# A change to a kernel

A Trainium2 kernel in raw Bass. Each change is traced through the code before it is run; then its result is given, and at the end why.

## The inputs

From the reference program:

~~~python
kernel_name = 'mk_dlrm_tower_d1_rec_r8_147a77'
~~~

The reference program's inputs, by name, type and shape:

~~~text
dense_ctx: float32 [512, 16]
ids: int32 [512, 16]
tbl_0: float32 [1250, 256]
tbl_1: float32 [1250, 256]
tbl_2: float32 [12500, 256]
tbl_3: float32 [1000, 256]
tbl_4: float32 [12500, 256]
tbl_5: float32 [1250, 256]
tbl_6: float32 [12500, 256]
tbl_7: float32 [1000, 256]
tbl_8: float32 [1250, 256]
tbl_9: float32 [1250, 256]
tbl_10: float32 [1250, 256]
tbl_11: float32 [12500, 256]
tbl_12: float32 [12500, 256]
tbl_13: float32 [1250, 256]
tbl_14: float32 [12500, 256]
tbl_15: float32 [12500, 256]
W_top1: float32 [64, 512]
b_top1: float32 [512]
W_top2: float32 [512, 256]
b_top2: float32 [256]
W_top3: float32 [256, 1]
L0_rec_Ws: float32 [3, 16, 256]
L0_rec_bs: float32 [3, 16]
~~~

## The kernel

This version passes the check below. Parts that the changes do not touch are left out, as marked.

~~~python
from contextlib import ExitStack
import numpy as np
import concourse.bass as bass
from concourse import mybir
# ... lines 5 to 10 stand in the diff
GB = P // F
NT = 4
# ... lines 13 to 18 stand in the diff
HB = UB // NQ
HC = P
CB = 2
SB = NQ * CB
NJ = 4
TR = P // NJ
PAIRS = F * (F - 1) // 2
COLS = PAIRS + F
YC = CB * COLS
NS = NU + 1
H1, H2 = 512, 256
HC1, HC2 = H1 // P, H2 // P
ROWS = 96
KROWS = ROWS + F
VOCAB = [1250, 1250, 12500, 1000, 12500, 1250, 12500, 1000, 1250, 1250, 1250, 12500, 12500, 1250,
         12500, 12500]
# ... lines 35 to 72 stand in the diff
    with ctx:
        def sb(name, shape, dt=F32):
            return ctx.enter_context(nc.sbuf_tensor(name, shape, dt))
        def pb(name, shape):
            return ctx.enter_context(nc.psum_tensor(name, shape, F32))
        def sem(name):
            return ctx.enter_context(nc.semaphore(name))
        ids_sb = sb("ids_sb", [P, B // GB], I32)
        vocab_sb = sb("vocab_sb", [P, 3])
        idf = sb("idf", [P, B // GB])
        idw = sb("idw", [P, B // GB])
        idx = sb("idx", [P, B // GB], I32)
        X = sb("X", [P, NV, NT, E])
        XT = sb("XT", [P, NV, NQ, NC, HC])
        PR = sb("PR", [P, 2, NQ, NC, GB, COLS])
# ... lines 88 to 95 stand in the diff
        sel_sb = sb("sel_sb", [P, 2 * NJ, TR])
        w0_sb = sb("w0_sb", [P, NC, TR])
        w1l_sb = sb("w1l_sb", [P, NC, TR])
        w2l_sb = sb("w2l_sb", [P, NC, TR])
        b0row_sb = sb("b0row_sb", [1, TR])
        minus_half = sb("minus_half", [1, CB * F])
        bias_sb = sb("bias_sb", [P, 3])
        floor_sb = sb("floor_sb", [P, 3])
        lifted_sb = sb("lifted_sb", [P, 3])
        bias2 = sb("bias2", [P, 1])
        w1_sb = sb("w1_sb", [KROWS, H1])
        b1_sb = sb("b1_sb", [P, HC1])
        w2_sb = sb("w2_sb", [P, HC1, H2])
# ... lines 109 to 123 stand in the diff
        ident_in = sem("ident_in")
        bias_in = sem("bias_in")
        spread_in = sem("spread_in")
        consts_in = sem("consts_in")
        weights_in = sem("weights_in")
        dense_in = sem("dense_in")
        index_ready = sem("index_ready")
        dve_step = sem("dve_step")
        bias2_ready = sem("bias2_ready")
        minus_half_ready = sem("minus_half_ready")
        gathered = [[sem(f"gathered{v}{q}") for q in range(NQ)] for v in range(NV)]
        transposed = sem("transposed")
        xt_ready = sem("xt_ready")
        squared = sem("squared")
        dve_products = sem("dve_products")
        pool_products = sem("pool_products")
        u_ready = sem("u_ready")
        u_read = sem("u_read")
        y_ready = sem("y_ready")
        z0_ready = sem("z0_ready")
        mask_ready = sem("mask_ready")
        zx_ready = sem("zx_ready")
        zb_ready = sem("zb_ready")
# ... lines 147 to 155 stand in the diff
                eng.wait_ge(s, value)
        def halves_filled(n):
            return NQ * (n + 1)
        def dve_done(n, h=NQ - 1):
            return NU + h if isinstance(n, int) and n == NU - 1 else n + 1
# ... lines 161 to 212 stand in the diff
            sp.dma_start(ids_sb[:], ids).then_inc(ids_in, 16)
            sp.dma_start(ident_sb[:], ident).then_inc(ident_in, 16)
            sp.dma_start(bias_sb[:], bias).then_inc(bias_in, 16)
            for tile, src in ((w1l_sb, w1l), (w2l_sb, w2l), (w0_sb, w0), (mask_g_sb, mask_g),
                              (b0row_sb, b0row)):
                sp.dma_start(tile[:], src).then_inc(consts_in, 16)
            sp.wait_ge(xt_ready, 1)
            sp.dma_start(spread_sb[:], spread).then_inc(spread_in, 16)
            sp.wait_ge(xt_ready, 2 * NQ)
            for tile, src in ((sel_sb, sel), (w1_sb, w1), (b1_sb, b1), (w2_sb, w2), (b2_sb, b2),
# ... lines 223 to 230 stand in the diff
            h, f0, f1 = rect
            first = FIRST_PAIR[h]
            pr = pr[:, :, first:first + F // 2 * h].rearrange("q n (k f g) -> q n k f g", f=h, g=h)
            if (f0, f1) == (0, h):
                pr = pr.rearrange("q n k f g -> q n k (f g)")
# ... lines 236 to 251 left out
        def _(pool):
            def gather(n):
                wait(pool, transposed, halves_filled(n - NV))
                for g in range(NT):
# ... lines 256 to 259 left out
                    ).then_inc(gathered[n % NV][g // 2], 16)
# ... lines 261 to 265 left out
            for n in range(1, NU):
                wait(pool, y_ready, 2 * (n - 1))
                for qs in ([[0], [1]] if n == NU - 1 else [[0, 1]]):
                    pool.wait_ge(xt_ready, NQ * n + qs[-1] + 1)
                    pr, _, x = views(n, qs)
# ... lines 271 to 276 stand in the diff
                act.wait_ge(transposed, NQ * n + qs[-1] + 1)
                wait(act, dve_products, dve_done(n - NV))
                wait(act, pool_products, pool_done(n - NV))
                wait(act, u_ready, n - NV + 1)
                _, t, x = views(n, qs)
                act.activation(x, t, ACT.Copy).then_inc(xt_ready, len(qs))
            def square(n):
                wait(act, y_ready, 2 * (n - 1))
                act.wait_ge(xt_ready, halves_filled(n))
                pr, _, x = views(n, (0, 1))
                act.activation(pr[:, :, PAIRS:COLS], x.rearrange("q (n f) -> q n f", f=F), ACT.Square,
                               scale=ROOT_HALF).then_inc(squared, 1)
            def read_u(n):
                act.wait_ge(u_ready, n + 1)
                at = n * P
                act.activation(U[:, at:at + 3 * P].rearrange("q (k w) -> q k w", k=2)[:, :, 0:SB * F],
                               YD[:, 0:P].rearrange("q (k w) -> q k w", k=2), ACT.Copy)\
                    .then_inc(u_read, 1)
            def sum_y(n, h):
                act.wait_ge(y_ready, 2 * n + h + 1)
                for b in range(CB):
                    y = Y[:, h, b * COLS:(b + 1) * COLS]
                    k = CB * h + b
# ... lines 300 to 367 stand in the diff
            def link(ins):
                chain[0] += 1
                ins.then_inc(dve_step, 1)
                dve.wait_ge(dve_step, chain[0])
            dve.wait_ge(ids_in, 16)
            dve.wait_ge(vocab_in, 16)
            for cols in (slice(0, NT), slice(NT, B // GB)):
                link(dve.tensor_scalar(idw[:, cols], ids_sb[:, cols], 0.0, vocab_sb[:, 0:1], ALU.is_lt,
                                       ALU.mult))
                link(dve.scalar_tensor_tensor(out=idf[:, cols], in0=idw[:, cols],
                                              scalar=vocab_sb[:, 1:2], in1=ids_sb[:, cols],
                                              op0=ALU.add, op1=ALU.add))
                dve.tensor_scalar(idx[:, cols], idf[:, cols], vocab_sb[:, 1:2], vocab_sb[:, 2:3],
                                  ALU.max, ALU.min).then_inc(index_ready, 1)
            dve.memset(minus_half[:], -0.5).then_inc(minus_half_ready, 1)
            link(dve.memset(zz[:, 0, SB:2 * SB], 0.0))
            dve.wait_ge(bias_in, 16)
            dve.tensor_scalar(bias2[:], bias_sb[:, 0:1], 2.0, None, ALU.mult)\
# ... lines 386 to 400 stand in the diff
                    zx[:, b0:b1, :],
                    zz[:, s, b0:b1].rearrange("q (b x) -> q b x", x=1).broadcast_to([P, nb, F]),
# ... lines 403 to 429 stand in the diff
            for n in range(NU):
                wait(dve, y_ready, 2 * (n - 1))
                left = [(8, pool_rows(n), 8)] if pool_rows(n) < 8 else []
                if n == 0:
                    for q in range(NQ):
                        dve.wait_ge(xt_ready, q + 1)
                        for rect in [(4, 0, 4)] + left + [(2, 0, 2), (1, 0, 1)]:
                            last = products(n, [q], rect)
                    last.then_inc(dve_products, 1)
                elif n < NU - 1:
                    dve.wait_ge(xt_ready, halves_filled(n))
                    for rect in left:
                        products(n, [0, 1], rect)
                    if n == 2:
                        dve.wait_ge(mask_ready, 1)
                    if n >= 2:
# ... lines 446 to 488 stand in the diff
                wait(pe, xt_ready, halves_filled(n - 2))
                wait(pe, dve_products, dve_done(n - 2))
                for h in range(NQ):
                    pe.wait_ge(gathered[v][h], 32 * r + 32)
                    for c in range(NC):
                        last = pe.transpose(
                            T[:, v, h, c, :],
                            X[:, v, 2 * h:2 * h + 2, :].rearrange("q g (e c) -> q c (g e)", c=NC)
                            [:, c, :], ident_sb[:])
                    last.then_inc(transposed, 1)
            def layer_u(n, v):
                pe.wait_ge(xt_ready, halves_filled(n))
                wait(pe, u_read, n)
                for l, w in enumerate((w1l_sb, w2l_sb)):
                    for c in range(NC):
                        for j in range(NJ):
                            last = pe.matmul(
                                YD[TR * j:TR * j + TR, SB * F * l:SB * F * (l + 1)], w[:, c, :],
# ... lines 507 to 521 stand in the diff
                pe.wait_ge(squared, n + 1)
                wait(pe, z0_ready, 2 * (n - 1) + h + 1)
                for c in range(NC):
                    for j in range(NJ):
                        pe.matmul(
                            Y[TR * j:TR * j + TR, h, 0:YC], w0_sb[:, c, :],
                            PR[:, v, h, c, CB * j:CB * (j + 1), :].rearrange("q b s -> q (b s)"),
                            start=c == 0, stop=False)
                for j in range(NJ):
                    out_d = Y[TR * j:TR * j + TR, h, 0:YC].rearrange("q (b s) -> q b s", b=CB)
                    last = pe.matmul(out_d[:, :, PAIRS:COLS], b0row_sb[:],
                                     minus_half[:].rearrange("q (b f) -> q b f", b=CB),
                                     start=False, stop=True)
                last.then_inc(y_ready, 1)
            def spread_rows(s):
                b0, b1 = stage_blocks(s) if isinstance(s, int) else (0, 2 * SB)
# ... lines 538 to 592 stand in the diff
            transpose(1, 1, 0)
            def step(n, v, r):
                first = n if isinstance(n, int) else LOOP[0]
                if first >= 1:
                    contract(n - 1, 1 - v, 0)
# ... lines 598 to 649 stand in the diff
    p = np.arange(P)
    first = np.concatenate([[0], np.cumsum(VOCAB)[:-1]])
    vocab = np.stack([np.tile(v, GB) for v in (np.array(VOCAB), first, first + np.array(VOCAB) - 1)],
                     axis=1).astype(f32)
    def stationary(l):
        w = np.zeros((2, EH, NC, 2, F), f32)
        for h in range(2):
            w[h, :, :, h, :] = a["L0_rec_Ws"][l].T.reshape(EH, NC, F)
# ... lines 658 to 666 left out
    return {
# ... lines 668 to 675 left out
        "bias": np.stack([np.tile(b, P // F) for b in bs], axis=1),
# ... lines 677 to 696 left out
~~~

## The check

Each version is built for the chip and then run in the instruction-level simulator with its race detector on. The run must end, and the outputs must be finite and agree with the reference within bounds. A version can fail by a data race, a semaphore race, a deadlock, NaN or inf, wrong values, a read of memory that it has not written, or a refusal by the build. The simulator fills memory that was never written with NaN and refuses most reads of bytes that still belong to an earlier tile.

## Change 1, to the kernel above

~~~diff
--- before.py
+++ after.py
@@ -5,6 +5,7 @@
 F32 = mybir.dt.float32
 I32 = mybir.dt.int32
 ACT = mybir.ActivationFunctionType
+AX = mybir.AxisListType
 ALU = mybir.AluOpType
 B, F, E = 512, 16, 256
 P = 128
@@ -13,6 +14,7 @@
 UB = NT * GB
 NU = B // UB
 NV = 2
+NPR = 3
 EH = 64
 NC = E // EH
 NQ = 2
@@ -35,38 +37,21 @@
 FIRST_PAIR = {8: 0, 4: 64, 2: 96, 1: 112}
 ROOT_HALF = float(np.sqrt(np.float32(0.5)))
 POOL_ROWS = {0: 0, NU - 2: 6, NU - 1: 6}
-TAIL_SHARE = {(NU - 2, 0): 2, (NU - 1, 0): 2, (NU, 1): 2}
-LOOP = range(3, 11)
-CHUNKS = [(0, 6), (6, 12), (12, 16)]
-SELECT, HIDDEN1, HIDDEN2, OUTPUT = range(4)
-FIRST_PIECE = (0, 1, 1 + HC1, 1 + HC1 + HC2)
-DVE_PIECES = [(1, HIDDEN1, 0), (1, HIDDEN1, 1), (2, HIDDEN1, 1), (2, HIDDEN1, 3), (2, HIDDEN2, 1)]
-SLOT = 192
-MLP_STEPS = {
-    11: [(0, SELECT, 0)],
-    12: [(0, HIDDEN1, 0), (0, HIDDEN1, 1)],
-    13: [(0, HIDDEN1, 2), (0, HIDDEN1, 3)],
-    14: [(0, HIDDEN2, 0), (0, HIDDEN2, 1)],
-    15: [(0, OUTPUT, 0), (1, SELECT, 0)],
-}
+STAGES = [(s, l) for s in range(NU + 1) for l in range(2) if 0 <= s - l < NU]
+ACT_SHARE = {(NU - 2, 0): 2, (NU - 1, 0): 3, (NU, 1): 2, (NU - 3, 1): 0, (NU - 2, 1): 2}
+FOLDS = [(NU - 3, 1), (NU - 2, 1)]
+DVE_SUMS = [(NU - 2, 0), (NU - 1, 0), (NU, 1)]
+ACT_SUMS = STAGES[:STAGES.index((NU - 4, 1))] + [
+    (NU - 3, 0), (NU - 4, 1), (NU - 2, 0), (NU - 2, 1), (NU - 1, 0), (NU - 1, 1), (NU, 1)]
+CHUNKS = [(0, 2), (2, 4), (4, 6), (6, 8), (8, 10), (10, 12), (12, 16)]
+LAST = len(CHUNKS) - 1
+FIRST = 5
+PW = 2 * UB
+LOOP = range(FIRST + 2, NU - 1)
 def pool_rows(n):
     return POOL_ROWS.get(n, 4)
-def psum_done(piece):
-    _, phase, c = piece
-    return FIRST_PIECE[phase] + c + 1
-def sbuf_done(piece):
-    k, phase, c = piece
-    of = [(k, p, q) for p, n in enumerate((1, HC1, HC2, 1)) for q in range(n)]
-    return sum((q in DVE_PIECES) == (piece in DVE_PIECES) for q in of[:of.index(piece) + 1])
-def halves_of(s):
-    return [l for l in range(2) if 0 <= s - l < NU]
-def halves_before(s):
-    return sum(len(halves_of(k)) for k in range(s))
-def act_share(s, l):
-    return TAIL_SHARE.get((s, l), SB)
-STAGES = [(s, l) for s in range(NS) for l in halves_of(s)]
-ACT_SUMS = STAGES[:-4] + [(NU - 1, 0), (NU - 2, 1), (NU - 1, 1), (NU, 1)]
-OUTERS = STAGES
+def act_share(half):
+    return ACT_SHARE.get(half, SB)
 def build(nc, table, ids, vocab, ident, mask_g, spread, sel, w0, w1l, w2l, b0row, bias,
           w1, b1, w2, b2, w3, dense, out):
     ctx = ExitStack()
@@ -88,8 +73,9 @@
         U = sb("U", [P, (NS + 2) * 2 * SB * F])
         zz = sb("zz", [P, NS + 1, 2 * SB])
         z2 = sb("z2", [P, NU, SB])
+        pair = sb("pair", [P, 3, 2, SB])
         zx = sb("zx", [P, 2 * SB, F])
-        prod = sb("prod", [P, 2, 2 * SB, F, F])
+        prod = sb("prod", [P, NPR, 2 * SB, F, F])
         ident_sb = sb("ident_sb", [P, P])
         mask_g_sb = sb("mask_g_sb", [P, F])
         spread_sb = sb("spread_sb", [P, P])
@@ -109,15 +95,14 @@
         b2_sb = sb("b2_sb", [P, HC2])
         w3_sb = sb("w3_sb", [P, HC2])
         H = sb("H", [KROWS, B])
-        h1 = sb("h1", [P, HC1, B])
-        h2 = sb("h2", [P, HC2, B])
+        h1 = sb("h1", [P, 3, HC1, P])
+        h2 = sb("h2", [P, 3, HC2, P])
         y_sb = sb("y_sb", [1, B])
         T = pb("T", [P, 2, NQ, NC, HC])
         Y = pb("Y", [P, 2, 512])
         YD = pb("YD", [P, 512])
         ZB = pb("ZB", [P, 512])
         zb = ZB[:, 0:2 * SB * F].rearrange("q (b g) -> q b g", g=F)
-        zb_last = Y[:, 0, 0:2 * SB * F].rearrange("q (b g) -> q b g", g=F)
         mask_g_ps = ZB[:, P:P + F]
         ids_in = sem("ids_in")
         vocab_in = sem("vocab_in")
@@ -147,9 +132,20 @@
         prod_ready = sem("prod_ready")
         act_summed = sem("act_summed")
         dve_summed = sem("dve_summed")
-        mlp_psum = [sem(f"mlp_psum{k}") for k in range(len(CHUNKS))]
-        mlp_sbuf = [sem(f"mlp_sbuf{k}") for k in range(len(CHUNKS))]
-        mlp_dve = [sem(f"mlp_dve{k}") for k in range(len(CHUNKS))]
+        pool_step = sem("pool_step")
+        folded = sem("folded")
+        fold_summed = sem("fold_summed")
+        paired = sem("paired")
+        selected = sem("selected")
+        hidden1 = sem("hidden1")
+        hidden2 = sem("hidden2")
+        output = sem("output")
+        h_ready = sem("h_ready")
+        h1_ready = sem("h1_ready")
+        h1_dve = sem("h1_dve")
+        h2_ready = sem("h2_ready")
+        h2_dve = sem("h2_dve")
+        y_done = sem("y_done")
         stored = sem("stored")
         def wait(eng, s, value):
             if not isinstance(value, int) or value > 0:
@@ -161,52 +157,70 @@
         def pool_done(n, h=NQ - 1):
             return NU - 1 + h if isinstance(n, int) and n == NU - 1 else n
         def stage_blocks(s):
-            ls = halves_of(s)
-            return SB * ls[0], SB * (ls[-1] + 1)
-        def outer_done(s, l):
-            return OUTERS.index((s, l)) + 1
-        def act_done(s, l):
-            return ACT_SUMS.index((s, l)) + 1
-        def dve_sums_done(s, l):
-            return sum(act_share(*k) < SB for k in STAGES[:STAGES.index((s, l)) + 1])
-        def stage_zb(s):
-            return zb_last if s == NU else zb
+            return (SB if s == NU else 0), (SB if s == 0 else 2 * SB)
+        def outer_done(half):
+            return STAGES.index(half) + 1
+        def wait_sums(eng, half):
+            if half in ACT_SUMS:
+                eng.wait_ge(act_summed, ACT_SUMS.index(half) + 1)
+            if half in DVE_SUMS:
+                eng.wait_ge(dve_summed, DVE_SUMS.index(half) + 1)
+            if half in FOLDS:
+                eng.wait_ge(fold_summed, FOLDS.index(half) + 1)
+        def sum_to(half):
+            s, l = half
+            return zz[:, s + 1, SB:2 * SB] if l == 0 else z2[:, s - 1, :]
+        def sums_of(n0, n1):
+            return zz[:, n0:n1, 0:SB], zz[:, n0 + 1:n1 + 1, SB:2 * SB], z2[:, n0:n1, :]
         def stage_u(s):
             return U[:, s * P:(s + 1) * P].rearrange("q (b f) -> q b f", f=F)
         def samples(k):
             return slice(CHUNKS[k][0] * UB, CHUNKS[k][1] * UB)
+        def width(k):
+            return (CHUNKS[k][1] - CHUNKS[k][0]) * UB
         T_bank = [[T[:, p, q, :, :].rearrange("q c n -> q (c n)") for q in range(NQ)]
                   for p in range(2)]
-        def piece_psum(piece):
-            k, phase, c = piece
-            w = samples(k).stop - samples(k).start
-            slots = [YD[:, P + SLOT * i:P + SLOT * i + w] for i in range(2)]
-            if k == 0 or (k, phase) == (1, SELECT):
-                tile = slots[[q for q in MLP_STEPS.values() if piece in q][0].index(piece)]
-            elif k == 1:
-                tile = {HIDDEN1: T_bank[0][c // 2][:, w * (c % 2):w * (c % 2 + 1)],
-                        HIDDEN2: T_bank[1][c % 2][:, 0:w],
-                        OUTPUT: slots[1]}[phase]
+        def in_flow(k):
+            return k < LAST - 1
+        def selected_psum(k):
+            return YD[0:ROWS, P:P + width(k)]
+        def hidden1_psum(k, c):
+            w = width(k)
+            if in_flow(k):
+                return YD[:, P + w * c:P + w * (c + 1)]
+            if k < LAST:
+                return T_bank[0][c // 2][:, w * (c % 2):w * (c % 2 + 1)]
+            return (Y[:, 0, 0:w], Y[:, 1, 0:w], T_bank[0][0][:, 0:w], T_bank[0][1][:, 0:w])[c]
+        def hidden2_psum(k, c):
+            w = width(k)
+            return YD[:, P + w * (c + 1):P + w * (c + 2)] if in_flow(k) else T_bank[1][c][:, 0:w]
+        def bank_done(k, c, n):
+            return n if in_flow(k) else c // 2 * 2 + 2 if (k, n) == (LAST - 1, HC1) else c + 1
+        def output_psum(k):
+            w = width(k)
+            return Y[0:1, 0, 0:w] if k == LAST else YD[0:1, 3 * P:3 * P + w]
+        def h1_of(k, c):
+            return h1[:, 0 if in_flow(k) else k - LAST + 2, c, 0:width(k)]
+        def h2_of(k, c):
+            return h2[:, 0 if in_flow(k) else k - LAST + 2, c, 0:width(k)]
+        def dve_h1(k, c):
+            return k == LAST and c % 2 == 1
+        def dve_h2(k, c):
+            return k == LAST and c == 1
+        def wait_h1(eng, k, c):
+            if dve_h1(k, c):
+                eng.wait_ge(h1_dve, sum(dve_h1(m, d) for m in range(k + 1) for d in range(HC1)
+                                        if (m, d) <= (k, c)))
             else:
-                tile = {SELECT: slots[0],
-                        HIDDEN1: (Y[:, 0, 0:w], Y[:, 1, 0:w], T_bank[0][0][:, 0:w],
-                                  T_bank[0][1][:, 0:w])[c],
-                        HIDDEN2: T_bank[1][c % 2][:, 0:w],
-                        OUTPUT: Y[:, 0, 0:w]}[phase]
-            return tile[0:ROWS, :] if phase == SELECT else tile[0:1, :] if phase == OUTPUT else tile
-        def bank_done(piece):
-            k, phase, c = piece
-            return (k, phase, c // 2 * 2 + 1) if (k, phase) == (1, HIDDEN1) else piece
-        def wait_sbuf(eng, piece):
-            eng.wait_ge((mlp_dve if piece in DVE_PIECES else mlp_sbuf)[piece[0]], sbuf_done(piece))
-        def piece_sbuf(piece):
-            k, phase, c = piece
-            if phase in (SELECT, OUTPUT):
-                return H[0:ROWS, samples(k)] if phase == SELECT else y_sb[:, samples(k)]
-            return (h1 if phase == HIDDEN1 else h2)[:, c, samples(k)]
-        def piece_bias(piece):
-            _, phase, c = piece
-            return (b1_sb if phase == HIDDEN1 else b2_sb)[:, c:c + 1]
+                eng.wait_ge(h1_ready, sum(not dve_h1(m, d) for m in range(k + 1) for d in range(HC1)
+                                          if (m, d) <= (k, c)))
+        def wait_h2(eng, k, c):
+            if dve_h2(k, c):
+                eng.wait_ge(h2_dve, sum(dve_h2(m, d) for m in range(k + 1) for d in range(HC2)
+                                        if (m, d) <= (k, c)))
+            else:
+                eng.wait_ge(h2_ready, sum(not dve_h2(m, d) for m in range(k + 1) for d in range(HC2)
+                                          if (m, d) <= (k, c)))
         block = ctx.enter_context(nc.Block())
         @block.sync
         def _(sp):
@@ -223,8 +237,13 @@
                               (w3_sb, w3)):
                 sp.dma_start(tile[:], src).then_inc(weights_in, 16)
             sp.dma_start(H[ROWS:KROWS, :], dense).then_inc(dense_in, 16)
-            for k in range(len(CHUNKS)):
-                wait_sbuf(sp, (k, OUTPUT, 0))
+            for k in range(LAST - 1):
+                sp.wait_ge(z0_ready, 2 * CHUNKS[k][1])
+                wait_sums(sp, (CHUNKS[k][1], 1))
+                wait(sp, selected, k)
+                for l, src in enumerate(sums_of(*CHUNKS[k])):
+                    sp.dma_start(pair[:, l, :, :], src).then_inc(paired, 16)
+            sp.wait_ge(y_done, len(CHUNKS))
             sp.dma_start(out, y_sb[:]).then_inc(stored, 16)
             sp.wait_ge(stored, 16)
         def multiply(eng, pr, x0, x1, rect):
@@ -271,6 +290,22 @@
                     multiply(nc.gpsimd, pr, x, x, (8, 0, pool_rows(n))).then_inc(pool_products, 1)
                 if n < NU - 2:
                     gather(n + 2)
+            pool.wait_ge(bias_in, 16)
+            step = 0
+            for s, l in FOLDS:
+                pool.wait_ge(prod_ready, outer_done((s, l)))
+                q = prod[:, s % NPR, SB * l + act_share((s, l)):SB * (l + 1), :, :]\
+                    .rearrange("q b f g -> q b (f g)")
+                pool.tensor_scalar(q, q, bias_sb[:, l + 1:l + 2], 0.0, ALU.add, ALU.max)\
+                    .then_inc(pool_step, 1)
+                step += 1
+                pool.wait_ge(pool_step, step)
+                pool.tensor_tensor(q[:, :, 0:P], q[:, :, 0:P], q[:, :, P:2 * P], ALU.add)\
+                    .then_inc(pool_step, 1)
+                step += 1
+                pool.wait_ge(pool_step, step)
+                pool.tensor_tensor(q[:, :, 0:P // 2], q[:, :, 0:P // 2], q[:, :, P // 2:P], ALU.add)\
+                    .then_inc(folded, 1)
         @block.scalar
         def _(act):
             def fill(n, qs=(0, 1)):
@@ -300,68 +335,98 @@
                     last = act.activation(y, y, ACT.Relu, bias=bias2[:], scale=2.0,
                                           accum_out=zz[:, n, k:k + 1])
                 last.then_inc(z0_ready, 1)
-            def sum_prod(s, l, blocks=None):
-                act.wait_ge(prod_ready, outer_done(s, l))
-                for b in blocks or range(act_share(s, l)):
-                    q = prod[:, s % 2, SB * l + b, :, :]
-                    to = zz[:, s + 1, SB + b:SB + b + 1] if l == 0 else z2[:, s - 1, b:b + 1]
-                    last = act.activation(q, q, ACT.Relu, bias=bias_sb[:, l + 1:l + 2], accum_out=to)
-                if b == act_share(s, l) - 1:
+            def sum_prod(half, part=None):
+                s, l = half
+                mine = range(act_share(half))
+                act.wait_ge(prod_ready, outer_done(half))
+                for b in part or mine:
+                    q = prod[:, s % NPR, SB * l + b, :, :]
+                    last = act.activation(q, q, ACT.Relu, bias=bias_sb[:, l + 1:l + 2],
+                                          accum_out=sum_to(half)[:, b:b + 1])
+                if b == mine[-1]:
                     last.then_inc(act_summed, 1)
-            def evacuate(piece):
-                k, phase, c = piece
-                act.wait_ge(mlp_psum[k], psum_done(bank_done(piece)))
-                if phase in (SELECT, OUTPUT):
-                    ins = act.activation(piece_sbuf(piece), piece_psum(piece), ACT.Copy)
+            def read_selected(k):
+                act.wait_ge(selected, k + 1)
+                act.activation(H[0:ROWS, samples(k)], selected_psum(k), ACT.Copy).then_inc(h_ready, 1)
+            def read_hidden1(k, c):
+                act.wait_ge(hidden1, HC1 * k + bank_done(k, c, HC1))
+                act.activation(h1_of(k, c), hidden1_psum(k, c), ACT.Relu, bias=b1_sb[:, c:c + 1])\
+                    .then_inc(h1_ready, 1)
+            def read_hidden2(k, c):
+                act.wait_ge(hidden2, HC2 * k + bank_done(k, c, HC2))
+                act.activation(h2_of(k, c), hidden2_psum(k, c), ACT.Relu, bias=b2_sb[:, c:c + 1])\
+                    .then_inc(h2_ready, 1)
+            def read_output(k):
+                act.wait_ge(output, k + 1)
+                act.activation(y_sb[:, samples(k)], output_psum(k), ACT.Copy).then_inc(y_done, 1)
+            def read_tower(n):
+                k = (n - FIRST) // 2
+                if (n - FIRST) % 2 == 0:
+                    if 0 <= k - 1:
+                        for c in range(HC2):
+                            read_hidden2(k - 1, c)
+                    if 0 <= k and in_flow(k):
+                        read_selected(k)
                 else:
-                    ins = act.activation(piece_sbuf(piece), piece_psum(piece), ACT.Relu,
-                                         bias=piece_bias(piece))
-                ins.then_inc(mlp_sbuf[k], 1)
+                    if 0 <= k and in_flow(k):
+                        for c in range(HC1):
+                            read_hidden1(k, c)
+                    if 0 <= k - 1:
+                        read_output(k - 1)
             act.dma_start(vocab_sb[:], vocab).then_inc(vocab_in, 16)
             fill(0, (0,))
             fill(0, (1,))
             act.wait_ge(bias_in, 16)
             act.wait_ge(bias2_ready, 1)
-            for n in range(NU):
+            for n in range(NU - 1):
                 if n == 0:
                     fill(1)
                 if n >= 1:
                     read_u(n - 1)
-                if n == 12:
+                if n == FIRST + 2:
                     act.wait_ge(weights_in, 16 * 6)
-                for piece in MLP_STEPS.get(n - 1, []):
-                    evacuate(piece)
+                read_tower(n - 1)
                 if n >= 1:
                     sum_y(n - 1, 0)
                 square(n)
+                if n == 1:
+                    fill(2)
                 if n >= 1:
                     sum_y(n - 1, 1)
-                if 1 <= n < NU - 1:
+                if n >= 2:
                     fill(n + 1)
-                if n >= 2:
-                    for l in halves_of(n - 2):
-                        sum_prod(n - 2, l)
+                for half in STAGES:
+                    if half[0] == n - 2 and half != (NU - 4, 1):
+                        sum_prod(half)
+            square(NU - 1)
+            read_u(NU - 2)
+            read_tower(NU - 2)
+            sum_y(NU - 2, 0)
+            sum_prod((NU - 3, 0))
+            sum_y(NU - 2, 1)
+            sum_prod((NU - 4, 1))
+            read_tower(NU - 1)
+            sum_y(NU - 1, 0)
+            sum_prod((NU - 2, 0))
+            sum_y(NU - 1, 1)
             read_u(NU - 1)
-            for piece in MLP_STEPS[NU - 1]:
-                evacuate(piece)
-            sum_y(NU - 1, 0)
-            sum_prod(NU - 2, 0)
-            sum_y(NU - 1, 1)
-            evacuate((1, HIDDEN1, 2))
-            evacuate((1, HIDDEN1, 3))
-            sum_prod(NU - 2, 1, [0, 1])
-            sum_prod(NU - 1, 0)
-            sum_prod(NU - 2, 1, [2, 3])
-            sum_prod(NU - 1, 1)
-            sum_prod(NU, 1)
-            evacuate((2, SELECT, 0))
-            evacuate((1, HIDDEN2, 0))
-            evacuate((1, HIDDEN2, 1))
-            evacuate((2, HIDDEN1, 0))
-            evacuate((2, HIDDEN1, 2))
-            evacuate((1, OUTPUT, 0))
-            evacuate((2, HIDDEN2, 0))
-            evacuate((2, OUTPUT, 0))
+            sum_prod((NU - 2, 1))
+            act.wait_ge(selected, LAST)
+            read_tower(NU)
+            read_selected(LAST - 1)
+            sum_prod((NU - 1, 0))
+            sum_prod((NU - 1, 1))
+            sum_prod((NU, 1))
+            for c in range(HC1):
+                read_hidden1(LAST - 1, c)
+            read_selected(LAST)
+            read_hidden2(LAST - 1, 0)
+            read_hidden2(LAST - 1, 1)
+            read_hidden1(LAST, 0)
+            read_hidden1(LAST, 2)
+            read_output(LAST - 1)
+            read_hidden2(LAST, 0)
+            read_output(LAST)
         @block.vector
         def _(dve):
             chain = [0]
@@ -386,15 +451,12 @@
                 .then_inc(bias2_ready, 1)
             link(dve.tensor_scalar(floor_sb[:], bias_sb[:], -1.0, None, ALU.mult))
             link(dve.tensor_scalar(lifted_sb[:], bias_sb[:], float(F * F), None, ALU.mult))
-            def wait_sums(s, l):
-                dve.wait_ge(act_summed, act_done(s, l))
-                wait(dve, dve_summed, dve_sums_done(s, l))
             def spread_z(s):
                 b0, b1 = stage_blocks(s)
                 if s < NU:
                     dve.wait_ge(z0_ready, 2 * (s + 1))
                 if s >= 1:
-                    wait_sums(s - 1, 0)
+                    wait_sums(dve, (s - 1, 0))
                 wait(dve, zb_ready, s)
                 nb = b1 - b0
                 dve.tensor_tensor(
@@ -403,27 +465,34 @@
                     mask_g_ps.rearrange("q (x g) -> q x g", x=1).broadcast_to([P, nb, F]),
                     ALU.mult).then_inc(zx_ready, 1)
             def outer(s, ls):
-                if s >= 2:
-                    for l in halves_of(s - 2):
-                        wait_sums(s - 2, l)
+                for half in STAGES:
+                    if half[0] == s - NPR:
+                        wait_sums(dve, half)
                 dve.wait_ge(zb_ready, s + 1)
                 dve.wait_ge(u_read, min(s + 1, NU))
                 b0, b1 = SB * ls[0], SB * (ls[-1] + 1)
                 nb = b1 - b0
                 dve.tensor_tensor(
-                    prod[:, s % 2, b0:b1, :, :],
+                    prod[:, s % NPR, b0:b1, :, :],
                     stage_u(s)[:, b0:b1, :].rearrange("q b (f x) -> q b f x", x=1)
                     .broadcast_to([P, nb, F, F]),
-                    stage_zb(s)[:, b0:b1, :].rearrange("q b (x g) -> q b x g", x=1)
+                    zb[:, b0:b1, :].rearrange("q b (x g) -> q b x g", x=1)
                     .broadcast_to([P, nb, F, F]), ALU.mult).then_inc(prod_ready, len(ls))
-            def sum_prod(s, l):
-                dve.wait_ge(prod_ready, outer_done(s, l))
-                for b in range(act_share(s, l), SB):
-                    q = prod[:, s % 2, SB * l + b, :, :].rearrange("q f g -> q (f g)")
-                    to = zz[:, s + 1, SB + b:SB + b + 1] if l == 0 else z2[:, s - 1, b:b + 1]
+            def sum_prod(half):
+                s, l = half
+                dve.wait_ge(prod_ready, outer_done(half))
+                for b in range(act_share(half), SB):
+                    q = prod[:, s % NPR, SB * l + b, :, :].rearrange("q f g -> q (f g)")
                     last = dve.tensor_scalar(q, q, floor_sb[:, l + 1:l + 2], lifted_sb[:, l + 1:l + 2],
-                                             ALU.max, ALU.add, accum_out=to)
+                                             ALU.max, ALU.add, accum_out=sum_to(half)[:, b:b + 1])
                 last.then_inc(dve_summed, 1)
+            def sum_fold(half):
+                s, l = half
+                b0 = act_share(half)
+                dve.wait_ge(folded, FOLDS.index(half) + 1)
+                q = prod[:, s % NPR, SB * l + b0:SB * (l + 1), :, :].rearrange("q b f g -> q b (f g)")
+                dve.tensor_reduce(sum_to(half)[:, b0:SB], q[:, :, 0:P // 2], axis=AX.X, op=ALU.add)\
+                    .then_inc(fold_summed, 1)
             def products(n, qs, rect):
                 pr, t, x = views(n, qs)
                 return multiply(nc.vector, pr, t, x, rect)
@@ -446,43 +515,47 @@
                         spread_z(n - 2)
                     products(n, [0, 1], (4, 0, 4))
                     if n >= 2:
-                        outer(n - 2, halves_of(n - 2))
+                        outer(n - 2, [0] if n == 2 else [0, 1])
                     products(n, [0, 1], (2, 0, 2))
                     products(n, [0, 1], (1, 0, 1)).then_inc(dve_products, 1)
                 else:
                     dve.wait_ge(xt_ready, halves_filled(n))
-                    for rect in left + [(4, 0, 4), (2, 0, 2)]:
+                    for rect in left + [(4, 0, 4)]:
                         products(n, [0], rect)
+                    spread_z(n - 2)
+                    products(n, [0], (2, 0, 2))
                     products(n, [0], (1, 0, 1)).then_inc(dve_products, 1)
-                    spread_z(n - 2)
-                    products(n, [1], (4, 0, 4))
-                    outer(n - 2, halves_of(n - 2))
-                    for rect in left + [(2, 0, 2)]:
+                    outer(n - 2, [0])
+                    outer(n - 2, [1])
+                    for rect in [(4, 0, 4)] + left + [(2, 0, 2)]:
                         products(n, [1], rect)
                     products(n, [1], (1, 0, 1)).then_inc(dve_products, 1)
-            def evacuate(piece):
-                dve.wait_ge(mlp_psum[piece[0]], psum_done(bank_done(piece)))
-                dve.tensor_scalar(piece_sbuf(piece), piece_psum(piece), piece_bias(piece), 0.0,
-                                  ALU.add, ALU.max).then_inc(mlp_dve[piece[0]], 1)
-            s = NU - 2
-            spread_z(s)
-            outer(s, [0])
-            outer(s, [1])
-            sum_prod(s, 0)
-            s = NU - 1
-            spread_z(s)
+            def read_hidden(k, phase, c):
+                if phase == 1:
+                    dve.wait_ge(hidden1, HC1 * k + c + 1)
+                    dve.tensor_scalar(h1_of(k, c), hidden1_psum(k, c), b1_sb[:, c:c + 1], 0.0,
+                                      ALU.add, ALU.max).then_inc(h1_dve, 1)
+                else:
+                    dve.wait_ge(hidden2, HC2 * k + c + 1)
+                    dve.tensor_scalar(h2_of(k, c), hidden2_psum(k, c), b2_sb[:, c:c + 1], 0.0,
+                                      ALU.add, ALU.max).then_inc(h2_dve, 1)
+            spread_z(NU - 2)
+            outer(NU - 2, [0])
+            outer(NU - 2, [1])
+            sum_prod((NU - 2, 0))
+            spread_z(NU - 1)
+            outer(NU - 1, [0])
+            outer(NU - 1, [1])
+            sum_prod((NU - 1, 0))
+            spread_z(NU)
+            sum_fold((NU - 3, 1))
+            outer(NU, [1])
+            sum_prod((NU, 1))
+            sum_fold((NU - 2, 1))
             dve.wait_ge(weights_in, 16 * 6)
-            evacuate((1, HIDDEN1, 0))
-            evacuate((1, HIDDEN1, 1))
-            outer(s, [0])
-            sum_prod(s, 0)
-            spread_z(NU)
-            outer(s, [1])
-            outer(NU, [1])
-            sum_prod(NU, 1)
-            evacuate((2, HIDDEN1, 1))
-            evacuate((2, HIDDEN1, 3))
-            evacuate((2, HIDDEN2, 1))
+            read_hidden(LAST, 1, 1)
+            read_hidden(LAST, 1, 3)
+            read_hidden(LAST, 2, 1)
         @block.tensor
         def _(pe):
             def transpose(n, v, r):
@@ -507,15 +580,6 @@
                                 XT[:, v, :, c, CB * F * j:CB * F * (j + 1)],
                                 start=c == 0, stop=c == NC - 1)
                 last.then_inc(u_ready, 1)
-            def tower_step(n):
-                wait(pe, u_read, n)
-                if n == min(MLP_STEPS):
-                    pe.wait_ge(weights_in, 16 * 6)
-                    pe.wait_ge(dense_in, 16)
-                for done in MLP_STEPS.get(n - 1, []):
-                    wait_sbuf(pe, done)
-                for piece in MLP_STEPS.get(n, []):
-                    tower(piece)
             def contract(n, v, h):
                 pe.wait_ge(dve_products, dve_done(n, h))
                 wait(pe, pool_products, pool_done(n, h))
@@ -538,55 +602,65 @@
                 pe.wait_ge(zx_ready, s + 1)
                 if not isinstance(s, int):
                     pe.wait_ge(prod_ready, 2 * s - 1)
-                elif s == NU:
-                    pe.wait_ge(z0_ready, 2 * NU)
                 elif s >= 1:
-                    pe.wait_ge(prod_ready, outer_done(s - 1, halves_of(s - 1)[-1]))
-                zb_of = zb_last if isinstance(s, int) and s == NU else zb
-                pe.matmul(zb_of[:, b0:b1, :], spread_sb[:], zx[:, b0:b1, :], start=True, stop=True)\
+                    pe.wait_ge(prod_ready, outer_done((s - 1, min(s - 1, 1))))
+                pe.matmul(zb[:, b0:b1, :], spread_sb[:], zx[:, b0:b1, :], start=True, stop=True)\
                     .then_inc(zb_ready, 1)
-            def wait_sums(s, l):
-                pe.wait_ge(act_summed, act_done(s, l))
-                wait(pe, dve_summed, dve_sums_done(s, l))
-            def select(k, l, n0, n1):
-                if l == 0:
-                    pe.wait_ge(z0_ready, 2 * n1)
-                elif l == 1:
-                    wait_sums(n1 - 1, 0)
-                else:
-                    wait_sums(n1, 1)
-                src = (zz[:, n0:n1, 0:SB], zz[:, n0 + 1:n1 + 1, SB:2 * SB], z2[:, n0:n1, :])[l]
-                to = piece_psum((k, SELECT, 0))
-                to = to[TR * l:TR * (l + 1), (n0 - CHUNKS[k][0]) * UB:(n1 - CHUNKS[k][0]) * UB]\
-                    .rearrange("q (m s b) -> q m s b", s=UB // (NQ * CB), b=CB)
+            def select(to, l, src):
+                to = to[TR * l:TR * (l + 1), :].rearrange("q (m s b) -> q m s b", s=UB // (NQ * CB), b=CB)
                 for j in range(NJ):
                     for h in range(2):
                         last = pe.matmul(to[:, :, 4 * h + j, :], sel_sb[:, 2 * j + h, :],
                                          src.rearrange("q n (d b) -> q n d b", b=CB),
                                          start=True, stop=True)
                 return last
-            def tower(piece):
-                k, phase, c = piece
-                to = piece_psum(piece)
-                cols = samples(k)
-                if phase == SELECT:
-                    for l in range(3):
-                        last = select(k, l, *CHUNKS[k])
-                elif phase == HIDDEN1:
-                    wait_sbuf(pe, (k, SELECT, 0))
-                    last = pe.matmul(to, w1_sb[:, c * P:(c + 1) * P], H[:, cols], start=True, stop=True)
-                elif phase == HIDDEN2:
-                    for q in range(HC1):
-                        wait_sbuf(pe, (k, HIDDEN1, q))
-                        last = pe.matmul(to, w2_sb[:, q, c * P:(c + 1) * P], h1[:, q, cols],
-                                         start=q == 0, stop=q == HC1 - 1)
-                else:
-                    for q in range(HC2):
-                        wait_sbuf(pe, (k, HIDDEN2, q))
-                        last = pe.matmul(to, w3_sb[:, q:q + 1], h2[:, q, cols], start=q == 0,
-                                         stop=q == HC2 - 1)
-                last.then_inc(mlp_psum[k], 1)
+            def select_chunk(to, layers):
+                for l, src in enumerate(layers):
+                    last = select(to, l, src)
+                last.then_inc(selected, 1)
+            def first_hidden(k, cols):
+                w = 0 if not isinstance(k, int) else k
+                for c in range(HC1):
+                    pe.matmul(hidden1_psum(w, c), w1_sb[:, c * P:(c + 1) * P], H[:, cols],
+                              start=True, stop=True).then_inc(hidden1, 1)
+            def second_hidden(k, c):
+                w = 0 if not isinstance(k, int) else k
+                for q in range(HC1):
+                    last = pe.matmul(hidden2_psum(w, c), w2_sb[:, q, c * P:(c + 1) * P], h1_of(w, q),
+                                     start=q == 0, stop=q == HC1 - 1)
+                last.then_inc(hidden2, 1)
+            def outputs(k):
+                w = 0 if not isinstance(k, int) else k
+                for q in range(HC2):
+                    last = pe.matmul(output_psum(w), w3_sb[:, q:q + 1], h2_of(w, q), start=q == 0,
+                                     stop=q == HC2 - 1)
+                last.then_inc(output, 1)
+            def tower_select(n, k):
+                pe.wait_ge(u_read, n)
+                first = k if isinstance(k, int) else 1
+                if first == 0:
+                    pe.wait_ge(weights_in, 16 * 6)
+                    pe.wait_ge(dense_in, 16)
+                if first >= 1:
+                    pe.wait_ge(h1_ready, HC1 * k)
+                    wait(pe, y_done, k - 1)
+                if not isinstance(k, int) or in_flow(k):
+                    pe.wait_ge(paired, 16 * 3 * (k + 1))
+                    select_chunk(selected_psum(0), [pair[:, l, :, :] for l in range(3)])
+                if first >= 1:
+                    for c in range(HC2):
+                        second_hidden(k - 1, c)
+            def tower_hidden(n, k):
+                pe.wait_ge(u_read, n)
+                pe.wait_ge(h_ready, k + 1)
+                wait(pe, h2_ready, HC2 * k)
+                first_hidden(k, slice(PW * k, PW * (k + 1)) if isinstance(k, int)
+                             else bass.ds(PW * k, PW))
+                if not isinstance(k, int) or k >= 1:
+                    outputs(k - 1)
             pe.wait_ge(ident_in, 16)
+            for _ in range(10):
+                pe.matmul(ZB[:, 2 * P:3 * P], ident_sb[:], ident_sb[:], start=True, stop=True)
             transpose(0, 0, 0)
             pe.wait_ge(consts_in, 16 * 5)
             pe.wait_ge(minus_half_ready, 1)
@@ -598,52 +672,75 @@
                 if first == 1:
                     pe.matmul(mask_g_ps, ident_sb[:], mask_g_sb[:], start=True, stop=True)\
                         .then_inc(mask_ready, 1)
+                    transpose(2, 1 - v, 1)
                 if first == 2:
                     pe.wait_ge(spread_in, 16)
                 if first >= 2:
                     spread_rows(n - 2)
                 if first >= 1:
                     contract(n - 1, 1 - v, 1)
-                if 1 <= first < NU - 1:
+                if first >= 2:
                     transpose(n + 1, 1 - v, r + v)
-                if isinstance(n, int):
-                    tower_step(n)
-                layer_u(n, v)
             for n in range(LOOP[0]):
                 step(n, n % NV, n // NV)
-            with nc.tensor.Fori(0, len(LOOP) // NV) as i:
-                for k in range(NV):
-                    n = NV * i + LOOP[0] + k
-                    v = (LOOP[0] + k) % NV
-                    step(n, v, i + (LOOP[0] + k) // NV)
-            for n in range(LOOP[-1] + 1, NU):
-                step(n, n % NV, n // NV)
+                if n == FIRST:
+                    tower_select(n, 0)
+                if n == FIRST + 1:
+                    tower_hidden(n, 0)
+                layer_u(n, n % NV)
+            with nc.tensor.Fori(1, len(LOOP) // NV + 1) as i:
+                n = NV * i + FIRST
+                step(n, 1, i + FIRST // NV)
+                tower_select(n, i)
+                layer_u(n, 1)
+                step(n + 1, 0, i + FIRST // NV + 1)
+                tower_hidden(n + 1, i)
+                layer_u(n + 1, 0)
             last = (NU - 1) % NV
+            contract(NU - 2, 1 - last, 0)
+            spread_rows(NU - 3)
+            contract(NU - 2, 1 - last, 1)
+            tower_select(NU - 1, LAST - 1)
             contract(NU - 1, last, 0)
             spread_rows(NU - 2)
             contract(NU - 1, last, 1)
-            for done in MLP_STEPS[NU - 1]:
-                wait_sbuf(pe, done)
+            pe.wait_ge(h2_ready, HC2 * (LAST - 1))
+            layer_u(NU - 1, last)
+            spread_rows(NU - 1)
             pe.wait_ge(u_read, NU)
+            outputs(LAST - 2)
+            wait_sums(pe, (NU - 4, 1))
+            select_chunk(selected_psum(LAST - 1), sums_of(*CHUNKS[LAST - 1]))
+            pe.wait_ge(h_ready, LAST)
+            first_hidden(LAST - 1, samples(LAST - 1))
+            pe.wait_ge(y_done, LAST - 1)
+            n0, n1 = CHUNKS[LAST]
+            to = selected_psum(LAST)
+            select(to, 0, zz[:, n0:n1, 0:SB])
+            wait_sums(pe, (NU - 2, 0))
+            select(to[:, 0:3 * UB], 1, zz[:, n0 + 1:n1, SB:2 * SB])
+            spread_rows(NU)
+            select(to[:, 3 * UB:4 * UB], 1, zz[:, n1:n1 + 1, SB:2 * SB])
             for c in range(HC1):
-                tower((1, HIDDEN1, c))
-            spread_rows(NU - 1)
-            n0 = CHUNKS[2][0]
-            select(2, 0, n0, NU)
-            select(2, 1, n0, NU - 1)
-            select(2, 2, n0, NU - 2)
-            tower((1, HIDDEN2, 0))
-            spread_rows(NU)
-            tower((1, HIDDEN2, 1))
-            select(2, 1, NU - 1, NU)
-            select(2, 2, NU - 2, NU).then_inc(mlp_psum[2], 1)
+                wait_h1(pe, LAST - 1, c)
+            for c in range(HC2):
+                second_hidden(LAST - 1, c)
+            for half in STAGES:
+                if half[1] == 1 and half[0] > n0:
+                    wait_sums(pe, half)
+            select(to, 2, z2[:, n0:n1, :]).then_inc(selected, 1)
+            for c in range(HC2):
+                wait_h2(pe, LAST - 1, c)
+            pe.wait_ge(h_ready, LAST + 1)
+            first_hidden(LAST, samples(LAST))
+            outputs(LAST - 1)
             for c in range(HC1):
-                tower((2, HIDDEN1, c))
-            tower((1, OUTPUT, 0))
+                wait_h1(pe, LAST, c)
             for c in range(HC2):
-                tower((2, HIDDEN2, c))
-            wait_sbuf(pe, (1, OUTPUT, 0))
-            tower((2, OUTPUT, 0))
+                second_hidden(LAST, c)
+            for c in range(HC2):
+                wait_h2(pe, LAST, c)
+            outputs(LAST)
 def layout(inputs):
     f32 = np.float32
     a = {k: np.asarray(v) for k, v in inputs.items()}
~~~

### Trace

Step 1, hunks in order.
- Constants: AX, NPR=3; STAGES, ACT_SHARE, FOLDS, DVE_SUMS, ACT_SUMS; seven CHUNKS, LAST=6, FIRST=5, PW=64, LOOP=range(7,15).
- Buffers: `pair` is new, prod has 3 slots, h1 and h2 have 3 slots, zb_last is removed.
- Semaphores: per-chunk ones become selected, hidden1, hidden2, output, h_ready, h1_ready, h1_dve, h2_ready, h2_dve, y_done; paired, folded, fold_summed and pool_step are new.
- Helpers: PSUM placement in YD, T_bank and Y.
- SP: DMAs of sums into pair.
- Pool: a fold of two stages.
- ACT: read_* functions, an earlier fill(2), a new tail.
- DVE: wait for s-NPR, sum_fold, a new tail.
- PE: warm-up matmuls, tower_select and tower_hidden, Fori from 1, a new tail.

Step 2, space. prod grows by 8192 bytes to 24576, h1 and h2 shrink by 3072 together, pair adds 96. PR at 69632 is the largest buffer, so growth is small against 208 KiB. PSUM stays at T 4 banks, Y 2, YD 1, ZB 1.

Step 3, do ACT_SUMS and the ACT order agree? (12,1) is STAGES index 24, so the prefix ends with (12,0). The loop n=0..14 emits stages up to 12 except (12,1). The tail emits (13,0), (12,1), (14,0), (14,1), (15,0), (15,1), (16,1), exactly the list. DVE_SUMS order (14,0), (15,0), (16,1) matches the DVE tail. (13,1) has share 0 and lies only in FOLDS. The counts agree.

Step 4, prod with three slots. `if half[0] == s - NPR: wait_sums(dve, half)`. outer(3) waits for stage 0. outer(15) waits for (12,0) and (12,1); ACT does (12,1) after sum_y(14,1), which needs nothing of outer(15). outer(16) reuses slot 1 of stage 13 and waits for fold_summed 1, produced by sum_fold((13,1)) just before it on DVE. Slot 2, which pool folds for (14,1), is never reused. prod_ready: outer_done((s,1)) is 2s+1, matching the symbolic `2 * s - 1` for s-1.

Step 5, the pool fold. (13,1) covers blocks 4..7 and (14,1) blocks 6,7, while ACT takes 4,5. Relu(x+bias) comes first, then 256 to 128 to 64 columns, each after a pool_step wait (1, 2, then 3, 4). DVE reduces 64 columns into z2 [P,4] or [P,2]. The sum is complete, operands are SBUF fp32, and bias_in is awaited. No PSUM operand reaches pool.

Step 6, pair DMAs. Chunk k waits for z0_ready 2·n1 and (n1,1), so z2[n0:n1] and zz rows up to n1 are written. Can three transfers on one semaphore satisfy PE too soon? PE waits for 48(k+1), the full sum; chunk k+1 starts only at selected k+1, after PE saw all 48(k+1). That also closes the overwrite of pair. Chunk 4 needs (10,1), summed in ACT iteration 12, before PE step 13 blocks.

Step 7, YD between PE and ACT in flow. Is YD written while ACT reads it? At n=7 (k=1): tower_select waits for u_read 7, h1_ready 4, y_done 0; then selected, second_hidden(0), layer_u(7). ACT iteration 8 runs read_u(7) first, which waits for u_ready 8, so reads start after layer_u. tower_hidden(8,1) waits for u_read 8, h_ready 2, h2_ready 2. Next, tower_select(9,2) waits for h1_ready 8 and y_done 1. At n=13,14 the values are h1_ready 16, y_done 3, then h_ready 5, h2_ready 8. Each write waits for the last reads of the bank. Columns are 128..384 hidden1, 384..448 output, with u at 0..128.

Step 8, h1 and h2 slot 0. read_hidden1(k) waits for hidden1 4k+4; those matmuls follow second_hidden(k-1), and TensorE matmuls complete in program order. read_hidden2(k) likewise follows outputs(k-1). No overwrite race is left. In each 32-partition quadrant the accumulation groups in YD run one after another, so a start clears no open group.

Step 9, early fill(2). transpose(2,0,1) now sits before contract(0,h=1). Its waits are xt_ready 2, dve_products 1, gathered 64. gather(2) must stand before the pool loop, which begins at gather(3); those lines are left out. fill(2) waits for transposed 6 and u_ready 1. Could it overwrite XT before square(0) finishes? sum_y(0,0) has waited for y_ready 1, which needs squared 1. This closes.

Step 10, Fori. i=1..4 gives n=7,9,11,13 with v=1 and r=i+2, then n+1 with r=i+3. transpose(n+1, 1-v, r+v) uses (n+1)//2 both times; the last is transpose(15). H columns 64i are right.

Step 11, PE tail against the others, looking for a cycle. tower_select(15,5) needs u_read 15, h1_ready 20, y_done 4; ACT supplies them before sum_y(14,0). spread_rows(14) needs DVE spread_z(14), hence z0_ready 30 and (13,0), available after contract(14,·). PE waits for h2_ready 10: read_tower(15) comes after (12,1). layer_u(15), spread_rows(15), then u_read 16. ACT reaches read_u(15) after sum_y(15,1), served by contract(15,1). Then ACT blocks on selected 6, which PE gives after outputs(4) with no wait on later ACT work. No cycle.

Step 12, does select_chunk(5) write YD while ACT reads output(4)? `act.wait_ge(selected, LAST)` stands before read_tower(NU), so the read follows the chunk's last matmul; PE then waits for h_ready 6 and y_done 5 before writing YD again. The conflict is closed.

Step 13, last chunk. select 0 reads zz[12:16]; zx_ready 16 carried z0_ready 32. select 1 waits for (14,0), then after spread_rows(16) takes row 16, whose (15,0) sums DVE awaited. spread_rows(16) writes zb after prod_ready 31 and zx_ready 17, so removing zb_last leaves no ZB reader. select 2 waits for (13,1) to (16,1), both folds included.

Step 14, hidden banks. first_hidden(5) uses T_bank[0]; its readers ended with unit 14. Two pieces share a bank, and bank_done gives 2 or 4. second_hidden(5) uses T_bank[1], free after contract(15). first_hidden(6) uses Y and T_bank[0] after z0_ready 32 and h1_ready 24. The counts are 25 and 26 on h1_ready, 1 and 2 on h1_dve, 11..13 on h2_ready, 1 on h2_dve. outputs(6) writes Y bank 0 after wait_h1(6,0). y_done reaches 7, what SP awaits.

Step 15, small points. Warm-up matmuls write ZB columns 256..384, touched by nobody, from ident_sb after ident_in. ACT waits for weights_in at n=7, the first use of b1. DVE waits for it before its reads.

Step 16, weighing. No fault was found. The riskiest access is the write of chunk 5's selection into YD beside the output(4) read, closed by `act.wait_ge(selected, LAST)`. Remaining doubt lies in unprinted lines and the builder's handling of symbolic waits. The forecast is a pass.

Verdict before the run: it passes the check (chance of passing: 88 in 100).

### Result

The version passed the check.

## Why change 1 passed

A near version failed with a data race:

~~~text
PsumBankConflict: PSUM bank conflict (core 0): Activation READ(YD) and the earlier PE WRITE(YD) both use PSUM bank 6, partitions 0-31, and nothing orders them: the earlier instruction is PE instruction #1421 and engine Activation is only synchronized with PE instructions through #1417.
Prior Instruction I-2225 :  PE Matmult out=[dt.float32@YD_set+256:[[512, 128], [1, 64]]] in=[dt.float32@h1_set+384:[[1536, 128], [1, 64]], dt.float32@w2_sb_set+896:[[1024, 128], [1, 128]]] start_tensor_calc=False stop_tensor_calc=True tile_size=(128, 128) tile_position=(0, 0)  update:S[hidden2]++1
[cut]
~~~

From that version to this one:

~~~diff
--- before.py
+++ after.py
@@ -195,4 +195,6 @@
             w = width(k)
             return YD[:, P + w * (c + 1):P + w * (c + 2)] if in_flow(k) else T_bank[1][c][:, 0:w]
+        def bank_done(k, c, n):
+            return n if in_flow(k) else c // 2 * 2 + 2 if (k, n) == (LAST - 1, HC1) else c + 1
         def output_psum(k):
             w = width(k)
@@ -348,9 +350,9 @@
                 act.activation(H[0:ROWS, samples(k)], selected_psum(k), ACT.Copy).then_inc(h_ready, 1)
             def read_hidden1(k, c):
-                act.wait_ge(hidden1, HC1 * k + c + 1)
+                act.wait_ge(hidden1, HC1 * k + bank_done(k, c, HC1))
                 act.activation(h1_of(k, c), hidden1_psum(k, c), ACT.Relu, bias=b1_sb[:, c:c + 1])\
                     .then_inc(h1_ready, 1)
             def read_hidden2(k, c):
-                act.wait_ge(hidden2, HC2 * k + c + 1)
+                act.wait_ge(hidden2, HC2 * k + bank_done(k, c, HC2))
                 act.activation(h2_of(k, c), hidden2_psum(k, c), ACT.Relu, bias=b2_sb[:, c:c + 1])\
                     .then_inc(h2_ready, 1)
@@ -410,4 +412,5 @@
             read_u(NU - 1)
             sum_prod((NU - 2, 1))
+            act.wait_ge(selected, LAST)
             read_tower(NU)
             read_selected(LAST - 1)
~~~

`YD` is one PSUM bank holding the u columns and the in-flow tower pieces, so a read of one piece conflicts with a write of another. Inside the loop, `read_u(n - 1)` precedes `read_tower(n - 1)` on ACT; its u_ready wait puts the tower reads behind `layer_u`.

The tail lacks that: `read_tower(NU - 1)` calls `read_hidden2(4, c)` after `read_u(NU - 2)` only. The near version waited for hidden2 9 before reading piece 0, so the `second_hidden(4, 1)` matmuls could still be writing.

The message fits. Its write is at YD+256 (128 + 64·2, so c = 1), from h1+384 (slot 0, q = 3) and w2+896 (3·256 + 128). PE #1421 is the fourth matmul beyond #1417, the end of c = 0. The read is likely `read_hidden2(4, 0)`; the message names only its buffer.

`bank_done` returns n in flow, so the wait becomes 10. `act.wait_ge(selected, LAST)` similarly keeps `read_output(4)` behind chunk 5's selection in `YD`; its removal alone was not run.

The rule is in the message (nothing orders two engines on one bank and partitions). The Trainium skill's PSUM page says such TensorE and ScalarE accesses raise a hardware error on chip.

The trace in hindsight. The forecast was right. Step 12 decided most: it found the tail read of output(4) beside chunk 5's selection and closed it with the selected wait. The gap is the sibling place: step 7 orders reads behind `layer_u` only inside the flow, step 11 treats `read_tower(15)` only for deadlock, and step 14 applies `bank_done` only to chunk 5. So the pair the near version failed on, `read_hidden2(4, 0)` against `second_hidden(4, 1)`, was never closed by hidden2 10. Step 9 rested on left-out lines for gather(2). The pass settles, in the simulator, the doubts over those lines and the symbolic waits.

To carry over. When several small matmul outputs share a PSUM bank, check that each read waits for every matmul issued into that bank up to the next handshake, and recheck the peeled tail, where a wait that ordered the loop may be missing.
